# A change to a kernel

A Trainium2 kernel in raw Bass. Each change is traced through the code before it is run; then its result is given, and at the end why.

## The inputs

From the reference program:

~~~python
kernel_name = 'mk_sandwich_d2_jaxref_r4_243eb2'
~~~

The reference program's inputs, by name, type and shape:

~~~text
L0_attn_hidden_states: float32 [2, 1024, 512]
L0_attn_Wq: float32 [512, 512]
L0_attn_Wk: float32 [512, 512]
L0_attn_Wv: float32 [512, 512]
L0_attn_Wo: float32 [512, 512]
L0_ffn_w_gate: float32 [2048, 512]
L0_ffn_w_up: float32 [2048, 512]
L0_ffn_w_down: float32 [512, 2048]
L1_attn_q_a_w: float32 [384, 512]
L1_attn_q_a_ln_w: float32 [384]
L1_attn_q_b_w: float32 [3072, 384]
L1_attn_kv_a_w: float32 [192, 512]
L1_attn_kv_a_ln_w: float32 [128]
L1_attn_kv_b_w: float32 [4096, 128]
L1_attn_o_w: float32 [512, 2048]
L1_ffn_w_gate_up: float32 [4096, 512]
L1_ffn_w_proj: float32 [512, 2048]
~~~

## The kernel

This version passes the check below. Parts that the changes do not touch are left out, as marked.

~~~python
from contextlib import ExitStack
import numpy as np
import concourse.bass as bass
from concourse import mybir
F32 = mybir.dt.float32
F32R = mybir.dt.float32r
BF16 = mybir.dt.bfloat16
ACT = mybir.ActivationFunctionType
ALU = mybir.AluOpType
AX = mybir.AxisListType
P = 128
D = 512
# ... lines 13 to 20 left out
NH = 16
# ... lines 22 to 27 left out
NOPE, ROPE, VD, LAT, QL = 128, 64, 128, 128, 384
QHD = NOPE + ROPE
HALF1 = ROPE // 2
EPS_RMS = 1e-6
SCALE0, SCALE1 = float(HD0) ** -0.5, float(QHD) ** -0.5
# ... lines 33 to 35 left out
def wait(eng, sem, value):
    if isinstance(value, int) and value <= 0:
        return
    eng.wait_ge(sem, value)
# ... lines 40 to 42 left out
    def sb(self, name, shape, dt=F32, side="left"):
        return self.ctx.enter_context(self.nc.sbuf_tensor(f"{self.tag}_{name}", shape, dt, side=side))
    def ps(self, name, shape, dt=F32):
        return self.ctx.enter_context(self.nc.psum_tensor(f"{self.tag}_{name}", shape, dt))
    def sem(self, name):
        handle = self.nc.alloc_semaphore(name=f"{self.tag}_{name}")
        self.sems.append(handle)
        return handle
def f32(ap):
    return ap.bitcast(F32)
# ... lines 53 to 117 left out
def norm_transposed(nc, m, ident, src, tiles, xT_hl, loads=()):
# ... lines 119 to 132 left out
        m.sem(x) for x in ("normed", "turned", "high_done", "low_done", "eps_set"))
# ... lines 134 to 258 left out
def project_residual_norm(nc, m, ident, tiles, src, dst, oT, WoT_hl, xT_hl):
# ... lines 260 to 271 left out
    eps_set, o_high, o_low, y_full, z_done, sum_done, normed, turned, high_done, low_done = (m.sem(n) for n in (
# ... lines 273 to 275 left out
    with nc.Block() as block:
# ... lines 277 to 311 left out
        def _(act):
# ... lines 313 to 318 left out
            def high(t):
                if t < tiles:
                    wait(act, y_full, t - RING + 1)
                    nc.scalar.copy(ot_hl[:, t % RING, 0], oT(t)).then_inc(o_high, 1)
# ... lines 323 to 336 left out
        def _(dve):
# ... lines 338 to 350 left out
            for i in range(tiles + 6):
                if 0 <= i - 4 < tiles:
# ... lines 353 to 355 left out
                    nc.vector.tensor_scalar(xn[:, t % 2, :], z[:, r, :], mv[:, 1, r, 0:1], rstd[:, 1, r:r + 1],
                                            ALU.subtract, ALU.mult).then_inc(normed, 1)
# ... lines 358 to 360 left out
                if 0 <= i - 6 < tiles:
                    t = i - 6
                    dve.wait_ge(high_done, t + 1)
                    nc.vector.tensor_tensor(xT_hl[:, 1, :, t * P:(t + 1) * P],
                                            tbank[:, t % RING, :].rearrange("p (k t) -> p k t", k=KT),
                                            f32(xT_hl[:, 0, :, t * P:(t + 1) * P]), ALU.subtract).then_inc(low_done, 1)
# ... lines 367 to 371 left out
                if 0 <= i - 1 < tiles:
# ... lines 373 to 375 left out
                    nc.vector.tensor_scalar(z[:, r, :], ybank[:, r, :], mv[:, 0, r, 0:1], rstd[:, 0, r:r + 1],
                                            ALU.subtract, ALU.mult).then_inc(z_done, 1)
# ... lines 378 to 381 left out
        def _(pool):
            for i in range(-2, tiles + 1):
                if i + 2 < tiles:
                    t = i + 2
                    pool.wait_ge(o_high, t + 1)
# ... lines 387 to 412 left out
def front_layer0(nc, m, ident, src, weights, rope, qk_dram, v_dram, v32_dram):
# ... lines 414 to 439 left out
    v_high, rotated, ones_set = m.sem("v_high"), m.sem("rotated"), m.sem("ones_set")
    qk_stored = [m.sem(f"qk_stored{i}") for i in range(2)]
    v_stored = [m.sem(f"v_stored{i}") for i in range(2)]
# ... lines 443 to 455 left out
    with nc.Block() as block:
        @block.sync
        def _(sp):
# ... lines 459 to 479 left out
            for t in range(NT):
# ... lines 481 to 484 left out
                sp.dma_start(v_dram[b, :, tt].rearrange("g p c -> p g c"),
                             f32(v_rows[:, t % 2].rearrange("p (g j) c -> p g (j c)", g=KT))).then_inc(v_stored[t % 2], 16)
# ... lines 487 to 493 left out
            for i in range(2):
                sp.wait_ge(v_stored[i], 16 * NT // 2)
# ... lines 496 to 527 left out
        def _(act):
# ... lines 529 to 534 left out
            for kind, n in front_order():
                if kind == "S" and n < NT:
                    root(n)
                elif kind in "WXQK":
# ... lines 539 to 544 left out
                    nc.scalar.copy(split_to(kind, n, 0), in_blocks(u)).then_inc(high_done, 1)
                elif kind == "A" and n % 3 == 2:
                    t = n // 3
                    act.wait_ge(full[2], t + 1)
                    if t % TB in KT_FP32:
                        wait(act, v32_stored[t % 2], 16 * ((made_upto(t) - 1) // 2))
                        nc.scalar.copy(v32_rows[:, t % 2, :, 2 * HD0:3 * HD0], in_heads(t)).then_inc(v32_made, 1)
                    wait(act, v_stored[t % 2], 16 * (t // 2))
                    nc.scalar.copy(v_part(t, 2), in_heads(t)).then_inc(v_high, 1)
        @block.vector
        def _(dve):
# ... lines 556 to 561 left out
            def normalise(t):
# ... lines 563 to 567 left out
                nc.vector.tensor_scalar(xn[:, t % 2, :], x[:, t, :], mv[:, t, 0:1], rstd[:, t:t + 1],
                                        ALU.subtract, ALU.mult).then_inc(normed, 1)
            def rotate(t, w):
                tt = t % TB
                src = bank[:, t % 2, w, :].rearrange("p (h j d) -> p h j d", h=NH, j=2)
# ... lines 573 to 593 left out
            for kind, n in front_order():
# ... lines 595 to 598 left out
                elif kind in "WXQK":
                    u = use[kind, n]
                    dve.wait_ge(high_done, u + 1)
                    nc.vector.tensor_tensor(split_to(kind, n, 1), in_blocks(u), f32(split_to(kind, n, 0)),
                                            ALU.subtract).then_inc(low_done, 1)
                    if (kind, n) == ("X", 0):
                        normalise(1)
                elif kind == "A":
# ... lines 607 to 611 left out
                    else:
                        dve.wait_ge(v_high, t + 1)
# ... lines 614 to 631 left out
UNITS = [(0, (0, 1)), (0, (2, 3)), (1, (0, 1)), (1, (2, 3)), (1, (4, 5)), (1, (6, 7))]
U = len(UNITS)
# ... lines 634 to 667 left out
    for kind, _, e in steps_layer0():
        if kind in "MN":
# ... lines 670 to 672 left out
def attention_layer0(nc, m, ident, ident_bf, mask, qk_dram, v_dram, v32_dram, sums_dram, inverse_dram, out, next_load):
# ... lines 674 to 704 left out
    with nc.Block() as block:
        @block.sync
        def _(sp):
            def load_stack(h):
                b, g, j = h // NH, h % NH // GROUP_HEADS, h % GROUP_HEADS
                slot = h % STACKS
                if h >= STACKS:
                    sp.wait_ge(scores_full, (h - STACKS + 1) * U)
# ... lines 713 to 717 left out
            def load_values(group, quarter):
                b, g = divmod(group, KT)
                slot, kts = group % 2, slice(2 * quarter, 2 * quarter + 2)
                if group >= 2:
                    sp.wait_ge(values_done, (group - 1) * GROUP_HEADS * U)
# ... lines 723 to 861 left out
        def _(dve):
# ... lines 863 to 870 left out
            for kind, i, n in steps_layer0():
# ... lines 872 to 883 left out
                elif kind == "N":
# ... lines 885 to 889 left out
                    nc.vector.tensor_tensor(negmax_hl[0:TB, n % 2, 1, :], mbank[0:TB, u % 2, 0:P],
                                            f32(negmax_hl[0:TB, n % 2, 0, :]), ALU.subtract).then_inc(m_done, 1)
                elif kind == "O":
                    h, s = divmod(n, 2)
                    g, j = h // GROUP_HEADS, h % GROUP_HEADS
                    dve.wait_ge(values_done, h * U + (U if s else 2))
# ... lines 896 to 910 left out
        def _(pool):
            nc.gpsimd.memset(ones[:, :], 1.0).then_inc(ones_set, 1)
            def scale(group):
                pool.wait_ge(inverse_loaded[group % 2], 64 * (group // 2 + 1))
                pool.wait_ge(o_done, 2 * GROUP_HEADS * (group + 1))
                for s in range(2):
                    rows = out[:, group, s * SPAN:(s + 1) * SPAN]
                    nc.gpsimd.tensor_tensor(rows, rows, inverse[:, group % 2, s * SPAN:(s + 1) * SPAN], ALU.mult
                                            ).then_inc(scaled, 1)
            done = 0
            for kind, i, n in steps_layer0():
                if kind == "L" and n % U not in IN_FP32:
                    _, _, wide = pieces(n % U)
                    r = n % RING0
                    pool.wait_ge(exp_done, n + 1)
                    nc.gpsimd.tensor_tensor(probs_hl[:, r, 1, 0:wide], probs[:, r, 0:wide],
                                            f32(probs_hl[:, r, 0, 0:wide]), ALU.subtract).then_inc(low_done, 1)
                group, late = divmod(i - (U * (GROUP_HEADS - 1) + 8 + LAG), U * GROUP_HEADS)
                if kind == "P" and late == 14 and 0 <= group < GROUPS - 1:
                    scale(group)
                    done = group + 1
            for group in range(done, GROUPS):
                scale(group)
# ... lines 934 to 936 left out
def unit_events(u, last_unit):
    h, s = divmod(u, 2)
    more = lambda head: last_unit is None or head <= last_unit // 2
# ... lines 940 to 945 stand in the diff
        ev.append(("T", h, s, kt))
        ev += later
        later = []
        if follows:
            ev += [("S", nh, ns, n) for n in SCORES_AT[s][kt]]
            later = [("R", nh, ns, n) for n in SCORES_AT[s][kt]]
        if kt:
            ev.append(("P", h, s, kt - 1))
        if u > 0:
            ev += [("Y", (u - 1) // 2, (u - 1) % 2, n) for n in OUTPUTS_AT[s][kt]]
        if s == 1 and kt >= QT and more(h + 2):
            ev.append(("X", h + 2, 0, kt - QT))
    ev.append(("P", h, s, QT * (s + 1) - 1))
    ev += later
    ev.append(("O", h, s, 0))
# ... lines 961 to 966 stand in the diff
        ev += [("S", 0, 0, n)] + ([("R", 0, 0, n - 1)] if n else [])
    return ev + [("R", 0, 0, QT - 1)] + unit_events(0, None)
def last_events(units):
    ev = []
    for u in range(1, units):
        ev += unit_events(u, units - 1)
    return ev + [("Y", (units - 1) // 2, 1, tt) for tt in range(QT)]
WORK = 3
def numbered(events, before):
    seen, uses, sources = dict(before), 0, {}
    for kind, h, s, n in events:
        now = dict(seen)
        if kind in "TXY":
            slot = now["slot"] = uses % WORK
# ... lines 981 to 983 left out
        if kind == "P":
            now["source"] = sources["T", h, s, n]
        yield kind, h, s, n, now
# ... lines 987 to 993 stand in the diff
        return {**{k: sum(e[0] == k for e in ev) for k in kinds}, **{i: uses // WORK for i in slots}}
    start, per = counts(first), counts(body)
    run(numbered(first, {k: 0 for k in start}), 0)
    with eng.Fori(0, turns - 1) as it:
        run(numbered(body, {k: start[k] + it * per[k] for k in start}), it)
    done = turns - 1
    run(numbered(last_events(units), {k: start[k] + done * per[k] for k in start}), done)
def attention_layer1(nc, m, ident, ident_bf, mask, src, out):
    HB = 2
    units = 2 * HB
    turns = NH // HB
# ... lines 1005 to 1007 left out
    work = m.ps("work", [P, WORK, SPAN])
# ... lines 1009 to 1014 left out
    ones = m.sb("ones", [P, 1])
    qa_hl = m.sb("qa_hl", [P, 2, 2, S], F32R)
# ... lines 1017 to 1022 stand in the diff
    max_done = m.sem("max_done")
    exp_done = m.sem("exp_done")
# ... lines 1025 to 1027 left out
    o_high = m.sem("o_high")
    o_read = m.sem("o_read")
    x_high = m.sem("x_high")
    copied = m.sem("copied")
    staged = m.sem("staged")
# ... lines 1033 to 1038 stand in the diff
        first = sum(QT * s + i + 1 for i in range(n))
        return first, QT * s + n + 1
    def ring(n, s):
        return (n + QT * s) % RPT
    head_of = lambda it, h: it * HB + h
    block = m.ctx.enter_context(nc.Block())
    @block.sync
# ... lines 1046 to 1057 stand in the diff
        with sp.Fori(1, NH // 2) as i:
            for par in range(2):
                load(2 * i + par, par, ready=True)
    @block.tensor
    def _(pe):
        pe.sem_inc(values_done, RPT)
        def run(events, it):
            for kind, h, s, n, seen in events:
                hp = h % 2
                if kind in "TXY":
                    slot = seen["slot"]
                    pe.wait_ge(work_free[slot], seen[slot] + 1)
# ... lines 1070 to 1076 stand in the diff
                                             src["qT_hl"][:, b, j, n * SPAN:(n + 1) * SPAN],
                                             start=(i == 0), stop=(i == len(steps) - 1))
                    else:
                        if n == 2:
                            pe.wait_ge(staged, head_of(it, h) + 1)
# ... lines 1082 to 1084 left out
                    last.then_inc(work_full[slot], 1)
                elif kind == "S":
                    if s == 0 and n == 0:
                        for i in range(WORK):
# ... lines 1089 to 1093 left out
                    for c in range(0, (t + 1) * P, SPAN):
                        cols = slice(c, min(c + SPAN, (t + 1) * P))
                        steps = [(qa_hl[:, hp, a, rows], src["kT_hl"][:, b, cols]) for a, b in THREE]
                        steps += [(q_stack[:, hp, rows], src["kpe"][:, part, cols]) for part in range(2)]
# ... lines 1098 to 1105 left out
                elif kind == "T":
# ... lines 1107 to 1111 left out
                    last.then_inc(work_full[slot], 1)
                elif kind == "P":
# ... lines 1114 to 1118 left out
                    for i, (a, b) in enumerate(THREE):
                        last = pe.matmul(obank[:, c:SPAN], src["v_hl"][:, a, n, :], pT_hl[:, ring(n, s), b, c:SPAN],
                                         start=(n == 0 and i == 0), stop=(n == QT * (s + 1) - 1 and i == 2))
                    last.then_inc(values_done, 1)
# ... lines 1123 to 1129 stand in the diff
                    last.then_inc(work_full[slot], 1)
        each_turn(pe, turns, units, run)
    @block.scalar
    def _(act):
        act.sem_inc(exp_done, S_AHEAD)
        def run(events, it):
            for kind, h, s, n, seen in events:
                hp, slot = h % 2, seen.get("slot")
                if kind == "S":
                    first, wide = tile_of(s, n)
                    row_slot = (hp * 2 + s) * QT + n
# ... lines 1141 to 1144 left out
                elif kind == "T":
                    c = max(0, n - QT * s) * P
                    act.wait_ge(work_full[slot], seen[slot] + 1)
                    act.wait_ge(values_done, seen["T"] + 1)
                    nc.scalar.copy(pT_hl[:, ring(n, s), 0, c:SPAN], work[:, slot, c:SPAN]).then_inc(turned_high, 1)
                elif kind == "X" and n < 3:
                    act.wait_ge(work_full[slot], seen[slot] + 1)
                    if n < 2:
# ... lines 1153 to 1158 stand in the diff
                        act.wait_ge(work_full[i], seen[i])
                    nc.scalar.copy(oT_hl[:, s, 0, :], obank[:, :]).then_inc(o_high, 1)
        each_turn(act, turns, units, run)
    @block.vector
    def _(dve):
        for i in range(WORK):
# ... lines 1165 to 1168 left out
        def run(events, it):
            for kind, h, s, n, seen in events:
                hp, slot = h % 2, seen.get("slot")
                row_slot = (hp * 2 + s) * QT + n
# ... lines 1173 to 1181 left out
                elif kind == "T":
# ... lines 1183 to 1185 left out
                    nc.vector.tensor_tensor(pT_hl[:, r, 1, c:SPAN], work[:, slot, c:SPAN], f32(pT_hl[:, r, 0, c:SPAN]),
                                            ALU.subtract).then_inc(work_free[slot], 1)
                elif kind == "X" and n < 2:
                    cols = slice(n * SPAN, (n + 1) * SPAN)
                    dve.wait_ge(x_high, 2 * head_of(it, h) + n + 1)
                    nc.vector.tensor_tensor(qa_hl[:, hp, 1, cols], work[:, slot, :], f32(qa_hl[:, hp, 0, cols]),
                                            ALU.subtract).then_inc(work_free[slot], 1)
                elif kind == "X" and n == 3:
                    dve.wait_ge(work_full[slot], seen[slot] + 1)
                    nc.vector.tensor_copy(q_stack[:, hp, SPAN:S], work[:, slot, :]).then_inc(work_free[slot], 1)
                elif kind == "Y":
                    dve.wait_ge(work_full[slot], seen[slot] + 1)
                    dve.wait_ge(inverse_done, seen["Y"] + 1)
                    t = QT * s + n
                    nc.vector.scalar_tensor_tensor(out=out[:, t, :], in0=work[:, slot, :],
                                                   scalar=row[:, 2, row_slot:row_slot + 1], in1=out[:, t, :],
                                                   op0=ALU.mult, op1=ALU.add).then_inc(work_free[slot], 1)
                elif kind == "O":
                    dve.wait_ge(o_high, seen["O"] + 1)
                    nc.vector.tensor_tensor(oT_hl[:, s, 1, :], obank[:, :], f32(oT_hl[:, s, 0, :]),
                                            ALU.subtract).then_inc(o_read, 1)
        each_turn(dve, turns, units, run)
        for i in range(WORK):
            dve.wait_ge(work_free[i], 24 * NH // WORK + 1)
    @block.gpsimd
    def _(pool):
        nc.gpsimd.memset(ones[:, :], 1.0).then_inc(ones_set, 1)
        pool.wait_ge(ones_set, 1)
        def pool_wait(sem, value):
            wait(pool, sem, value)
            pool.sem_inc(passed, 1)
        def run(events, it):
            for kind, h, s, n, seen in events:
                if kind == "G":
                    for i in range(WORK):
                        pool_wait(work_full[i], seen[i])
                    x = src["qpe"][:, :, bass.ds(head_of(it, h) * ROPE, ROPE)]
                    nc.gpsimd.tensor_tensor(q_stage[:, :, 0:ROPE], x, ones[:, :, None].to_broadcast([P, TB, ROPE]),
                                            ALU.mult).then_inc(copied, 1)
# ... lines 1225 to 1230 stand in the diff
WBANKS = 3 * HT
TURN_CHUNKS = 12
NGR = D // GROUP
WB, RATIO = 4, 2
def chunk_events(e, kinds):
    late = {"A": 0, "B": 1, "C": 1, "E": 1, "L": 2, "M": 3}
    return [(kind, 0, 0, e - late[kind]) for kind in kinds if 0 <= e - late[kind] < TURN_CHUNKS]
def finish_events(u, step):
    if step == 0:
        return [("S", u, 0, t) for t in range(QT // HT)]
    return [("S", u, 0, t) for t in range(QT // HT, QT)] + [("V", u, 0, 0), ("Q", u, 0, 0), ("I", u, 0, 0)]
def group_events(half, turn_next=True, first=False, last=False, quantise=False, finish=False):
    ev = []
    beside = lambda kinds: chunk_events((half * SPANS + sp) * HT + ht, kinds) if quantise else []
    banks = iter([("W", half, i, 0) for i in range(WBANKS)] if turn_next else [])
    for sp in range(SPANS):
        for ht in range(HT):
            ev.append(("H", half, sp, ht))
            if sp >= 1:
                ev += [e for e in [next(banks, None)] if e]
            before = (half, sp - 1) if sp else (1 - half, SPANS - 1)
            if sp or not first:
                ev += beside("AB") + [("D", *before, t) for t in range(ht * QT // HT, (ht + 1) * QT // HT)]
            else:
                ev += beside("AB")
# ... lines 1256 to 1269 left out
def each_group(eng, run, quantise, finish=False):
    kinds = "HKDWABCELMRSVQIZ"
# ... lines 1272 to 1285 left out
def feed_forward(nc, m, ident, xT_hl, acc, gate, up, down, ternary=None, chunks=None, rows=None):
# ... lines 1287 to 1303 left out
    if chunks is not None:
# ... lines 1305 to 1309 left out
        scale = m.sb("scale", [P, WB, NGR], BF16)
# ... lines 1311 to 1357 left out
    def _(sp):
# ... lines 1359 to 1376 left out
        if chunks is None:
# ... lines 1378 to 1380 left out
            if rows is not None:
                src, dst = rows
# ... lines 1383 to 1416 left out
    def _(pe):
        pe.sem_inc(y_full, 1)
        def run(events, it):
            for kind, half, a, b, seen in events:
                if kind == "W":
                    to = 1 - half
                    if a == 0:
                        pe.wait_ge(loaded[to], load_count(it, half))
# ... lines 1425 to 1461 left out
    def _(act):
        if ternary is not None:
            act.sem_inc(w_read, 2)
        def run(events, it):
            for kind, half, a, b, seen in events:
# ... lines 1467 to 1473 left out
                elif kind == "K":
# ... lines 1475 to 1479 left out
                    nc.scalar.copy(h_hl[:, a % 2, b, 0, :], hid[:, b, :]).then_inc(h_high, 1)
                elif kind == "A":
                    act.wait_ge(chunk_loaded[b % 2], 8 * seen["A"] + (16 - 8 * (b % 2)))
                    act.wait_ge(quant_done, seen["A"] + 1)
                    nc.scalar.copy(wb[:, b % WB, :], chunk[:, b % 2, :]).then_inc(cast_done, 1)
# ... lines 1485 to 1496 left out
    def _(dve):
# ... lines 1498 to 1507 left out
        def run(events, it):
            for kind, half, a, b, seen in events:
                if kind == "W" and ternary is None:
                    dve.wait_ge(w_high, seen["W"] + 1)
                    nc.vector.tensor_tensor(turned_to(1 - half, 1, a), bank_view(a), f32(turned_to(1 - half, 0, a)),
                                            ALU.subtract).then_inc(w_read, 1)
# ... lines 1514 to 1519 left out
                elif kind == "K" and ternary is not None:
                    dve.wait_ge(h_high, seen["K"] + 1)
                    nc.vector.tensor_tensor(h_hl[:, a % 2, b, 1, :], hid[:, b, :], f32(h_hl[:, a % 2, b, 0, :]),
                                            ALU.subtract).then_inc(h_low, 1)
# ... lines 1524 to 1535 left out
                elif kind == "E":
                    dve.wait_ge(scale_done, seen["E"] + 1)
                    dve.wait_ge(ratio_done, seen["E"] + 1)
                    nc.vector.reciprocal(inverse[:, :], scale[:, b % WB, :]).then_inc(inverse_made, 1)
# ... lines 1540 to 1550 left out
                elif kind == "S":
                    par = half % 2
                    dve.wait_ge(y_read, seen["D"] + 2)
                    nc.vector.bn_stats(stats[:, par, b, :], acc[:, half * QT + b, :]).then_inc(stats_done, 1)
                    dve.wait_ge(stats_done, seen["S"] + 1)
                    nc.vector.bn_aggr(mv[:, par, b, :], stats[:, par, b, :]).then_inc(mv_done, 1)
                elif kind == "V":
                    par = half % 2
                    dve.wait_ge(summed, half + 1)
                    dve.wait_ge(mv_done, QT * (half + 1))
                    nc.vector.scalar_tensor_tensor(out=var[:, par, :], in0=row_sums(half), scalar=EPS_LN / HID,
                                                   in1=mv[:, par, :, 1], op0=ALU.mult, op1=ALU.add).then_inc(var_done, 1)
                elif kind == "I":
                    par = half % 2
                    dve.wait_ge(root_done, half + 1)
                    wait(dve, z_done, QT * (half - 1))
                    nc.vector.reciprocal(rstd[:, par, :], root[:, par, :]).then_inc(rstd_done, 1)
# ... lines 1568 to 1578 left out
    def _(pool):
# ... lines 1580 to 1593 left out
        def run(events, it):
            for kind, half, a, b, seen in events:
# ... lines 1596 to 1599 left out
                elif kind == "K":
                    pool.wait_ge(h_high, seen["K"] + 1)
                    nc.gpsimd.tensor_tensor(h_hl[:, a % 2, b, 1, :], hid[:, b, :], f32(h_hl[:, a % 2, b, 0, :]),
                                            ALU.subtract).then_inc(h_low, 1)
                elif kind == "E":
                    pool.wait_ge(inverse_made, seen["E"] + 1)
                    pool.wait_ge(quant_done, seen["E"] + 1 + WB - RATIO)
                    nc.gpsimd.tensor_tensor(in_groups(ratio[:, b % RATIO, :]), in_groups(wb[:, b % WB, :]),
                                            per_group(inverse), ALU.mult).then_inc(ratio_done, 1)
                elif kind == "M":
                    r = ratio[:, b % RATIO, :]
                    pool.wait_ge(level_done, seen["M"] + 2)
                    nc.gpsimd.tensor_tensor(in_groups(r), in_groups(level[:, :]), per_group(scale[:, b % WB]), ALU.mult
                                            ).then_inc(l_step, 1)
                    pool.wait_ge(l_step, 2 * seen["M"] + 3)
                    nc.gpsimd.tensor_tensor(r, r, wb[:, b % WB, :], ALU.subtract).then_inc(l_step, 1)
# ... lines 1616 to 1627 left out
def residual_and_weights(nc, m, ident, src, dst, acc, w, waT, wpT, wabs_dram, wov_dram):
# ... lines 1629 to 1634 left out
    qa, kva = m.sb("qa", [P, 3, D]), m.sb("kva", [P, 2, D])
    qp = m.sb("qp", [P, NH // 2, QL])
    q_nope = m.sb("q_nope", [P, NH, QL])
# ... lines 1638 to 1645 stand in the diff
             bank_part(SPAN), waT[:, 0, c, 0:SPAN], waT[:, 1, c, 0:SPAN]) for c in range(KT)]
    jobs.append(([(kva[0:ROPE, 1, c * P:(c + 1) * P], c * ROPE) for c in range(KT)], bank_part(KT * ROPE, KT),
                 waT[:, 0, :, SPAN:SPAN + ROPE], waT[:, 1, :, SPAN:SPAN + ROPE]))
# ... lines 1649 to 1654 left out
    down_loaded, pe_loaded, kb_loaded, vb_loaded = (m.sem(n) for n in ("down_loaded", "pe_loaded", "kb_loaded", "vb_loaded"))
    q_loaded = [m.sem(f"q_loaded{i}") for i in range(NH // HEADS)]
    ow_loaded = [m.sem(f"ow_loaded{i}") for i in range(NH // HEADS)]
# ... lines 1658 to 1665 stand in the diff
        def _(sp):
            def load_rows(g):
                wait(sp, sum_done, QT * (g - 1))
                sp.dma_start(x[:, g % 2 * QT:(g % 2 + 1) * QT, :],
                             src[g * SPAN:(g + 1) * SPAN, :].rearrange("(t p) d -> p t d", p=P)).then_inc(x_loaded[g % 2], 16)
# ... lines 1671 to 1675 left out
                sp.dma_start(q_nope[:, i * HEADS:(i + 1) * HEADS, :], w["q_nope"][:, i * HEADS:(i + 1) * HEADS, :]
                             ).then_inc(q_loaded[i], 16)
            def load_ow(i):
# ... lines 1679 to 1688 stand in the diff
            load_rows(0)
            for e in range(2):
                sp.dma_start(qp[e * ROPE:(e + 1) * ROPE], w["qp"][e]).then_inc(pe_loaded, 16)
# ... lines 1692 to 1705 left out
            for h in range(NH):
# ... lines 1707 to 1714 left out
            for i in range(2):
                sp.wait_ge(a_stored[i], 16 * (NH // 2))
                sp.wait_ge(v_stored[i], 16 * (NH // 2))
        @block.tensor
        def _(pe):
# ... lines 1720 to 1741 left out
            for h in range(NH):
                if h + AHEAD < NH:
                    turn(h + AHEAD)
                if h == 0:
# ... lines 1746 to 1752 stand in the diff
                last.then_inc(a_full, 1)
# ... lines 1754 to 1760 stand in the diff
        def _(act):
            act.wait_ge(eps_set, 1)
            def root(t):
# ... lines 1764 to 1766 left out
            def copy_ow(h):
                act.wait_ge(turned, J + h + 1)
                wait(act, v_full, h - RING + 1)
                nc.scalar.copy(owT[:, h % RING, :], bank[:, (J + h) % RING, :]).then_inc(ow_copied, 1)
            for t in range(LEAD):
                root(t)
            for n, (blocks, view, hi, lo) in enumerate(jobs):
                act.wait_ge(turned, n + 1)
                nc.scalar.copy(hi, view(bank[:, n % RING])).then_inc(job_high, 1)
                if LEAD + n < NT:
                    root(LEAD + n)
            for h in range(AHEAD):
                copy_ow(h)
# ... lines 1780 to 1792 stand in the diff
            def row(t):
                if t < NT:
                    r = t % RING
                    nc.vector.bn_stats(stats[:, r, :], acc[:, t, :]).then_inc(stats_done, 1)
                if t >= LAG:
# ... lines 1798 to 1803 left out
                    nc.vector.tensor_scalar(z[:, r, :], acc[:, u, :], mv[:, r, 0:1], rstd[:, r:r + 1],
                                            ALU.subtract, ALU.mult).then_inc(z_done, 1)
# ... lines 1806 to 1811 left out
            for n, (blocks, view, hi, lo) in enumerate(jobs):
                dve.wait_ge(job_high, n + 1)
                nc.vector.tensor_tensor(lo, view(bank[:, n % RING]), f32(hi), ALU.subtract).then_inc(job_low, 1)
                if LEAD + n < NT + LAG:
                    row(LEAD + n)
# ... lines 1817 to 1831 stand in the diff
                g = t // QT
                pool.wait_ge(z_done, t + 1)
                pool.wait_ge(x_loaded[g % 2], 16 * (g // 2 + 1))
                nc.gpsimd.tensor_tensor(z[:, t % RING, :], z[:, t % RING, :], x[:, t % (2 * QT), :], ALU.add
                                        ).then_inc(sum_done, 1)
def latent_operands(nc, m, ident, xT_hl, waT, wpT, norm_w, rope, out, stores=()):
    WA = QL + LAT + ROPE
# ... lines 1839 to 1845 left out
    normed = m.sb("normed", [P, 2, QL + LAT])
    k_parts = m.sb("k_parts", [P, 2, 3, ROPE])
    k_stage = m.sb("k_stage", [P, 2, 2, 2 * ROPE], F32R)
    direct = m.sb("direct", [P, NH * ROPE])
    crossed = m.sb("crossed", [P, NH * ROPE])
# ... lines 1851 to 1858 left out
    (eps_set, d_full, d_read, sq_done, root_done, inv_done, norm_done, k_mul, k_sum, k_high, k_staged,
     v_high, v_low, t_full, t_high, t_low, k_full, k_read, p_full, p_read, p_sum) = (m.sem(n) for n in names)
    qT_hl, kT_hl, kpe, v_hl, qpe = (out[n] for n in ("qT_hl", "kT_hl", "kpe", "v_hl", "qpe"))
    stored = m.sem("stored")
    with nc.Block() as block:
# ... lines 1864 to 1905 left out
        def _(act):
            act.wait_ge(eps_set, 1)
            for i in range(TB + 1):
                if i < TB:
# ... lines 1910 to 1921 left out
                    for n, size in enumerate((QL, LAT)):
                        nc.scalar.activation(root[:, t % 2, n:n + 1], sums[:, t % 2, n:n + 1], ACT.Sqrt,
                                             bias=eps[:, 0:1], scale=1.0 / size).then_inc(root_done, 1)
                if i >= 1:
# ... lines 1926 to 1928 left out
                    nc.scalar.copy(qT_hl[:, 0, :, tok], tbank[:, 0:QL].rearrange("p (j t) -> p j t", j=3)).then_inc(t_high, 1)
                    nc.scalar.copy(kT_hl[:, 0, tok], tbank[:, QL:QL + P]).then_inc(t_high, 1)
                    act.wait_ge(k_full, t + 1)
                    nc.scalar.copy(kpe[:, :, tok], kbank[:, :].rearrange("p (a t) -> p a t", a=2)).then_inc(k_read, 1)
        @block.vector
        def _(dve):
            nc.vector.memset(eps[:, :], EPS_RMS).then_inc(eps_set, 1)
            for i in range(TB + 2):
                if i < TB:
                    t = i
                    par = t % 2
# ... lines 1940 to 1942 left out
                    nc.vector.tensor_tensor(k_parts[:, par, 0, :].rearrange("p (j d) -> p j d", j=2), key,
                                            cos[:, 1, t, None, :].to_broadcast([P, 2, HALF1]), ALU.mult).then_inc(k_mul, 1)
                    for j in range(2):
                        nc.vector.tensor_tensor(k_parts[:, par, 1, j * HALF1:(j + 1) * HALF1], key[:, 1 - j, :],
                                                sin[:, 1, t, j, :], ALU.mult).then_inc(k_mul, 1)
                    dve.wait_ge(root_done, 2 * t + 2)
                    nc.vector.reciprocal(inv[:, par, :], root[:, par, :]).then_inc(inv_done, 1)
                    dve.wait_ge(inv_done, t + 1)
                    wait(dve, t_full, t - 1)
                    wait(dve, v_low, t - 1)
                    for n, (a, b) in enumerate(((0, QL), (QL, QL + LAT))):
                        nc.vector.scalar_tensor_tensor(out=normed[:, par, a:b], in0=down[:, par, a:b],
                                                       scalar=inv[:, par, n:n + 1], in1=norm_w[:, a:b],
                                                       op0=ALU.mult, op1=ALU.mult).then_inc(norm_done, 1)
                if 0 <= i - 1 < TB:
# ... lines 1958 to 1960 left out
                    nc.vector.tensor_tensor(qT_hl[:, 1, :, tok], tbank[:, 0:QL].rearrange("p (j t) -> p j t", j=3),
                                            f32(qT_hl[:, 0, :, tok]), ALU.subtract).then_inc(t_low, 1)
                    nc.vector.tensor_tensor(kT_hl[:, 1, tok], tbank[:, QL:QL + P], f32(kT_hl[:, 0, tok]),
                                            ALU.subtract).then_inc(t_low, 1)
                if i >= 2:
# ... lines 1966 to 1968 left out
                    src = pbank[:, :, :].rearrange("p a (h j d) -> p (a h) j d", j=2, d=HALF1)
# ... lines 1970 to 1979 left out
        def _(pool):
            for i in range(TB + 2):
                if i < TB:
                    t = i
                    par = t % 2
# ... lines 1985 to 1993 left out
                    nc.gpsimd.tensor_tensor(k_stage[:, par, 1, 0:ROPE], k_parts[:, par, 2, :],
                                            f32(k_stage[:, par, 0, 0:ROPE]), ALU.subtract).then_inc(k_high, 1)
                    pool.wait_ge(k_high, 3 * t + 3)
                    nc.gpsimd.tensor_tensor(k_stage[:, par, 1, ROPE:2 * ROPE], k_parts[:, par, 2, :],
                                            f32(k_stage[:, par, 0, 0:ROPE]), ALU.subtract).then_inc(k_staged, 1)
                    pool.wait_ge(norm_done, 2 * t + 2)
                    nc.gpsimd.tensor_copy(v_hl[:, 0, t, :], normed[:, par, QL:QL + LAT]).then_inc(v_high, 1)
                    pool.wait_ge(v_high, t + 1)
                    nc.gpsimd.tensor_tensor(v_hl[:, 1, t, :], normed[:, par, QL:QL + LAT], f32(v_hl[:, 0, t, :]),
                                            ALU.subtract).then_inc(v_low, 1)
# ... lines 2004 to 2008 left out
def two_layers(nc, a, out):
# ... lines 2010 to 2019 left out
    def dram(name, shape, dt=F32):
        return nc.dram_tensor(name, shape, dt, kind="Internal").ap()
    tables = lambda cos, sin, layer: [(dst[:, i], a[f"{name}_{w}{layer}"]) for dst, name in ((cos, "cos"), (sin, "sin"))
                                      for i, w in enumerate("qk")]
# ... lines 2024 to 2031 stand in the diff
    tiles_of = lambda x: [x[o:o + P, c:c + D] for o in range(0, x.shape[0], P) for c in range(0, x.shape[1], D)]
    chunks = list(zip(tiles_of(a["L1_ffn_w_gate_up"]) + tiles_of(a["L1_ffn_w_proj"]), tiles_of(gate_up_q) + tiles_of(down_q)))
    with phase("all") as top:
# ... lines 2035 to 2040 left out
        with ExitStack() as _:
            after = hold.enter_context(phase("x0"))
            qk_dram = dram("qk_dram", [B, 2, KT, GROUP_HEADS, 2, HD0, S])
            v_dram = dram("v_dram", [B, KT, TB, P, 3 * D // KT])
            v32_dram = dram("v32_dram", [B, KT, len(KT_FP32), P, 3 * D // KT])
            sums_dram, inverse_dram = dram("sums_dram", [NH * B, S]), dram("inverse_dram", [NH * B, S])
# ... lines 2047 to 2138 left out
    for i, (width, scale) in enumerate(((HD0, SCALE0), (ROPE, SCALE1))):
# ... lines 2140 to 2147 left out
~~~

## The check

Each version is built for the chip and then run in the instruction-level simulator with its race detector on. The run must end, and the outputs must be finite and agree with the reference within bounds. A version can fail by a data race, a semaphore race, a deadlock, NaN or inf, wrong values, a read of memory that it has not written, or a refusal by the build. The simulator fills memory that was never written with NaN and refuses most reads of bytes that still belong to an earlier tile. The race detector takes semaphore waits and drains, with what follows from them, as order. Queue order serves between TensorE's matmuls and transposes, except in the row-tile case below; on another engine it does not order a compute instruction's write after an earlier compute instruction's read, whatever the distance. It also counts as data races, when nothing orders them, two engines on one PSUM bank and 32-partition quadrant, reads included; two matmuls from different row tiles of one tiling mode into one bank and quadrant; and two Pool instructions in which different Q7 cores both read or both write the same 16 partitions, the cores being counted from each operand's start partition. A wait on an engine's compute instruction covers its earlier compute instructions. Most reads of SBUF or PSUM bytes last written under another tensor's name are refused, padding included.

## Change 1, to the kernel above

~~~diff
--- before.py
+++ after.py
@@ -940,6 +940,10 @@
     follows = last_unit is None or u < last_unit
     nh, ns = divmod(u + 1, 2)
     ev, later = [], []
+    if s == 0 and more(h + 2):
+        ev.append(("U", h + 2, 0, 0))
+    if s == 1 and more(h + 1):
+        ev.append(("V", h + 1, 0, 0))
     if s == 1 and more(h + 2):
         ev.append(("G", h + 2, 0, 0))
     for kt in range(QT * (s + 1)):
@@ -961,6 +965,7 @@
     return ev
 def first_events():
     ev = []
+    ev += [("U", 0, 0, 0), ("U", 1, 0, 0), ("V", 0, 0, 0)]
     for h in range(2):
         ev += [("G", h, 0, 0)] + [("X", h, 0, n) for n in range(4)]
     for n in range(QT):
@@ -987,7 +992,7 @@
         seen[kind] = seen[kind] + 1
 def each_turn(eng, turns, units, run):
     first, body = first_events(), [e for u in range(1, units + 1) for e in unit_events(u, None)]
-    kinds, slots = "STRPGXOY", range(WORK)
+    kinds, slots = "STRPGXOYUV", range(WORK)
     def counts(ev):
         uses = sum(e[0] in "TXY" for e in ev)
         assert uses % WORK == 0
@@ -1017,6 +1022,7 @@
     oT_hl = m.sb("oT_hl", [P, 2, 2, SPAN], F32R)
     wabs = m.sb("wabs", [P, 2, 2, 3, LAT], F32R)
     wov = m.sb("wov", [P, 2, 2, D], F32R)
+    wabs_raw, wov_raw = m.sb("wabs_raw", [P, 2, 3, LAT]), m.sb("wov_raw", [P, 2, D])
     work_full = [m.sem(f"work_full{i}") for i in range(WORK)]
     work_free = [m.sem(f"work_free{i}") for i in range(WORK)]
     scores_full = m.sem("scores_full")
@@ -1033,6 +1039,7 @@
     zeroed = m.sem("zeroed")
     ones_set = m.sem("ones_set")
     passed = m.sem("passed")
+    wabs_high, wabs_low, wov_high, wov_low = (m.sem(n) for n in ("wabs_high", "wabs_low", "wov_high", "wov_low"))
     wabs_loaded = [m.sem(f"wabs_loaded{i}") for i in range(2)]
     wov_loaded = [m.sem(f"wov_loaded{i}") for i in range(2)]
     def tile_of(s, n):
@@ -1046,12 +1053,12 @@
     def _(sp):
         def load(h, par, ready=None):
             if ready is not None:
-                sp.wait_ge(x_high, 2 * (h - 1))
-            sp.dma_start(f32(wabs[:, par]), src["wabs_dram"][bass.ds(h, 1)].rearrange("o p a k c -> p (o a) k c")
+                sp.wait_ge(wabs_low, h - 1)
+            sp.dma_start(wabs_raw[:, par], src["wabs_dram"][bass.ds(h, 1)].rearrange("o p k c -> p (o k) c")
                          ).then_inc(wabs_loaded[par], 16)
             if ready is not None:
-                sp.wait_ge(o_high, 2 * h - 1)
-            sp.dma_start(f32(wov[:, par]), src["wov_dram"][bass.ds(h, 1)].rearrange("o p a c -> p (o a) c")
+                sp.wait_ge(wov_low, h - 1)
+            sp.dma_start(wov_raw[:, par], src["wov_dram"][bass.ds(h, 1)].rearrange("o p c -> p (o c)")
                          ).then_inc(wov_loaded[par], 16)
         load(0, 0)
         load(1, 1)
@@ -1070,7 +1077,7 @@
                 if kind == "X":
                     if n < 2:
                         if n == 0:
-                            pe.wait_ge(wabs_loaded[hp], 16 * (it * (HB // 2) + h // 2 + 1))
+                            pe.wait_ge(wabs_low, head_of(it, h) + 1)
                         steps = [(j, a, b) for j in range(3) for a, b in THREE]
                         for i, (j, a, b) in enumerate(steps):
                             last = pe.matmul(work[:, slot, :], wabs[:, hp, a, j, :],
@@ -1123,7 +1130,7 @@
                 elif kind == "Y":
                     pe.wait_ge(o_read, seen["O"] + 1)
                     if s == 0 and n == 0:
-                        pe.wait_ge(wov_loaded[hp], 16 * (it * (HB // 2) + h // 2 + 1))
+                        pe.wait_ge(wov_low, head_of(it, h) + 1)
                     for i, (a, b) in enumerate(THREE):
                         last = pe.matmul(work[:, slot, :], oT_hl[:, s, a, n * P:(n + 1) * P], wov[:, hp, b, :],
                                          start=(i == 0), stop=(i == 2))
@@ -1153,6 +1160,14 @@
                         nc.scalar.copy(qa_hl[:, hp, 0, n * SPAN:(n + 1) * SPAN], work[:, slot, :]).then_inc(x_high, 1)
                     else:
                         nc.scalar.copy(q_stack[:, hp, 0:SPAN], work[:, slot, :]).then_inc(work_free[slot], 1)
+                elif kind == "U":
+                    act.wait_ge(wabs_loaded[hp], 16 * (it * (HB // 2) + h // 2 + 1))
+                    nc.scalar.copy(wabs[:, hp, 0], wabs_raw[:, hp]).then_inc(wabs_high, 1)
+                elif kind == "V":
+                    act.wait_ge(wov_loaded[hp], 16 * (it * (HB // 2) + h // 2 + 1))
+                    for i in range(WORK):
+                        wait(act, work_full[i], seen[i])
+                    nc.scalar.copy(wov[:, hp, 0], wov_raw[:, hp]).then_inc(wov_high, 1)
                 elif kind == "O":
                     act.wait_ge(values_done, seen["P"] + RPT)
                     for i in range(WORK):
@@ -1225,6 +1240,16 @@
                     pool_wait(copied, seen["G"] + 1)
                     nc.gpsimd.tensor_tensor(q_stage[:, :, ROPE:2 * ROPE], x, f32(q_stage[:, :, 0:ROPE]), ALU.subtract
                                             ).then_inc(staged, 1)
+                elif kind == "U":
+                    hp = h % 2
+                    pool_wait(wabs_high, head_of(it, h) + 1)
+                    nc.gpsimd.tensor_tensor(wabs[:, hp, 1], wabs_raw[:, hp], f32(wabs[:, hp, 0]), ALU.subtract
+                                            ).then_inc(wabs_low, 1)
+                elif kind == "V":
+                    hp = h % 2
+                    pool_wait(wov_high, head_of(it, h) + 1)
+                    nc.gpsimd.tensor_tensor(wov[:, hp, 1], wov_raw[:, hp], f32(wov[:, hp, 0]), ALU.subtract
+                                            ).then_inc(wov_low, 1)
         each_turn(pool, turns, units, run)
 HT = HG // P
 SPANS = NT // QT
@@ -1638,8 +1663,8 @@
     k_b, v_b = m.sb("k_b", [P, NH, LAT]), m.sb("v_b", [P, NH, LAT])
     ow = m.sb("ow", [P, 2, KT, HEADS * P])
     owT = m.sb("owT", [P, RING, D])
-    wabs = m.sb("wabs", [P, 2, 2, 3, LAT], F32R)
-    wov = m.sb("wov", [P, 2, 2, D], F32R)
+    wabs = m.sb("wabs", [P, 2, 3, LAT])
+    wov = m.sb("wov", [P, 2, D])
     bank = m.ps("bank", [P, RING, SPAN])
     abank, vbank = m.ps("abank", [P, 2, SPAN]), m.ps("vbank", [P, 2, SPAN])
     jobs = [([(qa[:, i, c * P:(c + 1) * P], i * P) for i in range(3)] + [(kva[:, 0, c * P:(c + 1) * P], 3 * P)],
@@ -1658,8 +1683,7 @@
     (eps_set, stats_done, mv_done, std_done, rstd_done, z_done, sum_done) = (m.sem(n) for n in (
         "eps_set", "stats_done", "mv_done", "std_done", "rstd_done", "z_done", "sum_done"))
     turned, job_high, job_low, ow_copied = (m.sem(n) for n in ("turned", "job_high", "job_low", "ow_copied"))
-    a_full, v_full, a_high, v_high, a_low, v_low = (m.sem(n) for n in (
-        "a_full", "v_full", "a_high", "v_high", "a_low", "v_low"))
+    a_full, v_full, a_read, v_read = (m.sem(n) for n in ("a_full", "v_full", "a_read", "v_read"))
     a_stored, v_stored = ([m.sem(f"{n}{i}") for i in range(2)] for n in ("a_stored", "v_stored"))
     with nc.Block() as block:
         @block.sync
@@ -1679,10 +1703,10 @@
                 wait(sp, turned, J + HEADS * (i - 1) if i >= 2 else 0)
                 sp.dma_start(ow[:, i % 2], w["ow"][:, :, i * HEADS * P:(i + 1) * HEADS * P]).then_inc(ow_loaded[i], 16)
             def store_head(h):
-                sp.wait_ge(a_low, h + 1)
-                sp.dma_start(wabs_dram[h], f32(wabs[:, h % 2])).then_inc(a_stored[h % 2], 16)
-                sp.wait_ge(v_low, h + 1)
-                sp.dma_start(wov_dram[h], f32(wov[:, h % 2])).then_inc(v_stored[h % 2], 16)
+                sp.wait_ge(a_read, h + 1)
+                sp.dma_start(wabs_dram[h], wabs[:, h % 2]).then_inc(a_stored[h % 2], 16)
+                sp.wait_ge(v_read, h + 1)
+                sp.dma_start(wov_dram[h], wov[:, h % 2]).then_inc(v_stored[h % 2], 16)
             sp.dma_start(qa[:, :, :], w["qa"]).then_inc(down_loaded, 16)
             sp.dma_start(kva[:, 0, :], w["kva"][0]).then_inc(down_loaded, 16)
             sp.dma_start(kva[0:ROPE, 1, :], w["kva"][1]).then_inc(down_loaded, 16)
@@ -1746,7 +1770,7 @@
                     pe.wait_ge(kb_loaded, 16)
                 if h % HEADS == 0:
                     pe.wait_ge(q_loaded[h // HEADS], 16)
-                wait(pe, a_low, h - 1)
+                wait(pe, a_read, h - 1)
                 for j in range(3):
                     last = pe.matmul(abank[:, h % 2, j * P:(j + 1) * P], q_nope[:, h, j * P:(j + 1) * P],
                                      k_b[:, h, :], start=True, stop=True)
@@ -1754,7 +1778,7 @@
                 if h == 0:
                     pe.wait_ge(vb_loaded, 16)
                 pe.wait_ge(ow_copied, h + 1)
-                wait(pe, v_low, h - 1)
+                wait(pe, v_read, h - 1)
                 pe.matmul(vbank[:, h % 2, :], v_b[:, h, :], owT[:, h % RING, :], start=True, stop=True
                           ).then_inc(v_full, 1)
         @block.scalar
@@ -1780,13 +1804,10 @@
             for h in range(NH):
                 act.wait_ge(a_full, h + 1)
                 wait(act, a_stored[h % 2], 16 * (h // 2))
-                nc.scalar.activation(wabs[:, h % 2, 0], abank[:, h % 2, 0:3 * P].rearrange("p (j c) -> p j c", j=3),
-                                     ACT.Copy, scale=SCALE1).then_inc(a_high, 1)
+                nc.scalar.activation(wabs[:, h % 2], abank[:, h % 2, 0:3 * P].rearrange("p (j c) -> p j c", j=3),
+                                     ACT.Copy, scale=SCALE1).then_inc(a_read, 1)
                 if h + AHEAD < NH:
                     copy_ow(h + AHEAD)
-                act.wait_ge(v_full, h + 1)
-                wait(act, v_stored[h % 2], 16 * (h // 2))
-                nc.scalar.activation(wov[:, h % 2, 0], vbank[:, h % 2, :], ACT.Copy, scale=1.0).then_inc(v_high, 1)
         @block.vector
         def _(dve):
             nc.vector.memset(eps[:, :], EPS_LN).then_inc(eps_set, 1)
@@ -1817,15 +1838,9 @@
             for t in range(LEAD + J, NT + LAG):
                 row(t)
             for h in range(NH):
-                dve.wait_ge(a_high, h + 1)
-                nc.vector.scalar_tensor_tensor(out=wabs[:, h % 2, 1],
-                                               in0=abank[:, h % 2, 0:3 * P].rearrange("p (j c) -> p j c", j=3),
-                                               scalar=SCALE1, in1=f32(wabs[:, h % 2, 0]), op0=ALU.mult,
-                                               op1=ALU.subtract).then_inc(a_low, 1)
-                dve.wait_ge(v_high, h + 1)
-                nc.vector.scalar_tensor_tensor(out=wov[:, h % 2, 1], in0=vbank[:, h % 2, :], scalar=1.0,
-                                               in1=f32(wov[:, h % 2, 0]), op0=ALU.mult, op1=ALU.subtract
-                                               ).then_inc(v_low, 1)
+                dve.wait_ge(v_full, h + 1)
+                wait(dve, v_stored[h % 2], 16 * (h // 2))
+                nc.vector.tensor_copy(wov[:, h % 2], vbank[:, h % 2, :]).then_inc(v_read, 1)
         @block.gpsimd
         def _(pool):
             for t in range(NT):
@@ -2024,8 +2039,8 @@
     rows = lambda x: x.rearrange("b s d -> (b s) d")
     x0, y_out = rows(a["L0_attn_hidden_states"]), rows(out)
     x1, x2, x3 = (dram(f"x{i}", [NT * P, D]) for i in (1, 2, 3))
-    wabs_dram = dram("wabs_dram", [NH, P, 2, 3, LAT])
-    wov_dram = dram("wov_dram", [NH, P, 2, D])
+    wabs_dram = dram("wabs_dram", [NH, P, 3, LAT])
+    wov_dram = dram("wov_dram", [NH, P, D])
     waT_dram = dram("waT_dram", [P, 2, KT, QL + LAT + ROPE])
     wpT_dram = dram("wpT_dram", [P, 2, 3, NH * ROPE])
     gate_up_q, down_q = dram("gate_up_q", [2 * HID, D], BF16), dram("down_q", [D, HID], BF16)
~~~

### Trace

1. Hunks in diff order.
- `unit_events` gains ("U", h+2) at s == 0 and ("V", h+1) at s == 1.
- `first_events` gains U0, U1, V0. `each_turn` counts kinds U and V.
- `attention_layer1` gains `wabs_raw` and `wov_raw` in SBUF, plus semaphores `wabs_high`, `wabs_low`, `wov_high`, `wov_low`.
- SP loads fp32 raw weights into the new buffers, guarded by `wabs_low` and `wov_low`.
- PE waits on `wabs_low` and `wov_low` instead of the load semaphores.
- ACT copies the high parts on U and V; Pool subtracts to make the low parts.
- `residual_and_weights` stores unsplit weights: `a_read` and `v_read` replace four semaphores, ACT reads `abank`, DVE reads `vbank`.
- `wabs_dram` and `wov_dram` lose their split dimension.

2. Producer phase, SBUF side. For head h, ACT waits `a_full` h+1 and `a_stored[h % 2]` 16*(h//2), then writes `wabs[:, h % 2]` and increments `a_read`. At h=0 the store wait is skipped; at h=2 it is 16, the one store of head 0; at h=15 it is 112, the seven earlier odd stores. SP stores after `a_read` h+1. DVE does the same with `v_full`, `v_stored` and `v_read`. Every overwritten slot has had its store waited for.

3. Producer phase, PSUM side. PE waits `a_read` h-1 before rewriting `abank[:, h % 2]`: at h=2 the value is 1, which is head 0 read. `v_read` does the same for `vbank`. The removed ACT wait on `v_full` protected its own read of `vbank` and, through `v_high`, DVE's, which now waits on `v_full` itself; `copy_ow` still has `wait(act, v_full, h - RING + 1)` for `owT`. The DVE copy reads one fp32 PSUM tensor into SBUF, which the PSUM page of the Trainium skill allows. Nothing printed still names `a_high`, `a_low`, `v_high` or `v_low` in this function. This hunk holds.

4. Shapes of the reload. `wabs_dram[bass.ds(h,1)]` is [1, P, 3, LAT], viewed as p (o k) c = [P, 3, 128], matching `wabs_raw[:, par]`. `wov_dram` gives [P, 512], matching `wov_raw[:, par]`. ACT writes `wabs[:, hp, 0]`, [P, 3, LAT], from the same shape. Pool reads and writes SBUF only. The new buffers add 3072 + 4096 bytes per partition; the total cannot be formed from the printed lines.

5. Does U overwrite `wabs` while PE still reads it? U for head h+2 stands at the start of unit (h, 0). The X events of head h come earlier in the list, and ACT handled X n=0 and n=1 with `act.wait_ge(work_full[slot], seen[slot] + 1)`, which follows the last matmul that reads `wabs`. ACT's copy is therefore behind those reads. Pool writes the low part only after `wabs_high`, so it inherits that order, and PE then waits `wabs_low`. Closed by the `work_full` wait.

6. Does V overwrite `wov` under Y? V for head h+1 stands at the start of unit (h, 1). Its slot was last used by Y of head h-1, and Y (h-1, 1) is emitted in unit (h, 0). ACT waits `work_full[i]` to `seen[i]` for all three slots, so all earlier uses have completed. Pool follows through `wov_high`. Ordered.

7. Raw buffers. The load of head h into slot par waits `wabs_low` h-1: for h=2 this is 1, so Pool's subtract of head 0 is done, and that subtract waited on ACT's copy. `wov_low` is alike. Pool's additional `passed` increments go to a semaphore whose waiters, if any, are left out.

8. SP queue against the event order, first turn. Loads go wabs0, wov0, wabs1, wov1 unguarded, then wabs2 (needs U0), wov2 (needs V0), wabs3 (U1), wov3 (V1), wabs4 (U2). ACT meets U0, U1, V0, U2, then in the body V1, U3, V2, U4. U2 needs wabs2, which needs only U0. U3 needs wabs3, behind wov2 (V0). U4 needs wabs4, behind wov3 (V1, unit 1). No cycle appears here.

9. Counts of U and V over the run. HB = 2, so units = 4 and turns = 8. The body is `for u in range(1, units + 1)`, units 1 to 4, with `last_unit` None, so `more` is always true.
- u=1: (0,1) gives V1.
- u=2: (1,0) gives U3.
- u=3: (1,1) gives V2.
- u=4: (2,0) gives U4.

The body runs for `it` 0 to 6, since `Fori(0, turns - 1)` is followed by the last part numbered with `done = turns - 1` = 7. V heads are 0 at the start, 2·it+1 and 2·it+2 in the body (1 to 14), and in the last part V1 at it=7, head 15. That is 16 heads, correct.

10. U heads are 0, 1, 2 at the start, then 2·it+3 and 2·it+4 in the body. At it=0 these are 3 and 4; at it=3 they are 9 and 10; at it=6 they are 15 and 16. Head 16 does not exist, because NH = 16. X and G reach only h=3 in the body, head 15, so they do not share this excess. Can the extra U be harmless? ACT runs `act.wait_ge(wabs_loaded[hp], 16 * (it * (HB // 2) + h // 2 + 1))` with h=4, hp=0, it=6: 16 * (6 + 2 + 1) = 144.

11. Increments of `wabs_loaded[0]`: `load(0, 0)` once, then `sp.Fori(1, NH // 2)` with i = 1 to 7 loads heads 2, 4, ..., 14. That is 8 loads, 8 * 16 = 128. No printed line raises it again, and 128 never reaches 144. At it=5 the same wait is 128, for head 14, and it is met. So the sixteen real heads pass, and only the last loop trip sticks.

12. The consequence: ACT stops at the start of unit 4 of trip 6. Pool's U there waits `wabs_high` for 17, which only that ACT copy would raise. PE's T and S work then waits on ACT's results, DVE behind it, and the block never ends. In the last part U is correctly suppressed: u=2 asks `more(3)`, 3 <= 1, false. The excess head comes from the loop body only.

13. Weighing. The buffer hand-overs in steps 2 to 8 are ordered by the quoted waits, and no earlier race or illegal operand was found. The unmet wait of 144 against 128 is certain on every schedule. The forecast is a hang in layer 1's attention, in the final trip of the loop.

Verdict before the run: it deadlocks (chance of passing: 3 in 100).

### Result

The version deadlocked.

~~~text
DeadlockException: Deadlock detected!
simulate(): machine quiescent with 30 timeline(s) still parked — deadlock:
  core 0 I-16177: parked on SemWait { wait: SyncWait { sync_type: semaphore, id: 142, ant_name: Some("l1a0_exp_done"), wait_mode: sem_ge_reg, wait_value: None, wait_reg: Some("PE_tmp_16174") }, receive_overhead_ns: 29 }
  core 0 I-16854: parked on SemWait { wait: SyncWait { sync_type: semaphore, id: 158, ant_name: Some("l1a0_wabs_loaded0"), wait_mode: sem_ge_reg, wait_value: None, wait_reg: Some("Activation_tmp_16851") }, receive_overhead_ns: 8 }
  core 0 I-17320: parked on SemWait { wait: SyncWait { sync_type: semaphore, id: 144, ant_name: Some("l1a0_turned_high"), wait_mode: sem_ge_reg, wait_value: None, wait_reg: Some("DVE_tmp_17317") }, receive_overhead_ns: 7 }
[cut]
~~~

## Trying a fix

Steps 10 to 12 found this: the Activation park on `l1a0_wabs_loaded0` is U's 144 against 128 (`wait_value` prints None). PE's `exp_done` and DVE's `turned_high` follow; the rest is cut. `("U", h + 2, 0, 0)` at `s == 0` needs the s == 1 units, beside G.

~~~diff
--- before.py
+++ after.py
@@ -941,5 +941,5 @@
     nh, ns = divmod(u + 1, 2)
     ev, later = [], []
-    if s == 0 and more(h + 2):
+    if s == 1 and more(h + 2):
         ev.append(("U", h + 2, 0, 0))
     if s == 1 and more(h + 1):
~~~

U0 and U1 stay in front; the body gives heads 2·it+2 and 2·it+3, ending with 14 and 15, and the last part gives none. The largest wait becomes 128, which the eight loads meet. U still precedes X of its head and follows the `work_full` waits of X two heads earlier. SP's load order gains no cycle. The remaining risk is a race or a wrong value that the hang hid; that seems small. Chance of passing: 90 in 100.

The patched version passed the check.

The pass confirms that moving U to the `s == 1` units ends the hang and shows no second fault; the patched version was not run on a chip. It cures the fault. It gives up one unit of U's lead over X. That `exp_done` and `turned_high` "follow" is stated as fact, though it rests on left-out PE and DVE waits.

## Why change 1 failed

The deciding rule comes from the code: a wait above the total of all increments never ends. The Trainium skill's page on debugging hangs lists unsatisfiable semaphore waits as a cause, so a chip would hang too (not run). Before the change, PE waited for the loads itself, in X, and X for head h + 2 is emitted only in units with `s == 1`, so the loop body asked for no head above 15.

The trace in hindsight. The forecast was right, and steps 10 and 11 decided it. At the verdict, step 6 rested on the left-out lines that number `seen`, step 7 left the waiters on `passed` open, and step 12 rested on left-out PE and DVE waits.

The patched version keeps the hand-overs of steps 6 and 7, and its pass closes those two doubts for the simulator only. For step 12, the message shows PE and DVE parked, as forecast, but not the left-out lines that park them.

To carry over. When a look-ahead event is added to a software-pipelined loop whose body is built without an end guard, list the heads it reaches on the last trip and compare its largest wait on each semaphore with the total of that semaphore's increments.
